# Four residual graph layers with layer norm, attention and adjacency sums

A Trainium2 kernel in raw Bass, and a series of changes to it. Each change is traced through the code, then its result is given.

The kernel sends x through four residual layers: each centres and rectifies x, scales it, and mixes its rows by a masked softmax (layer 0), by query-key attention (layer 1) or by the adjacency matrix (layers 2 and 3). Five engine queues run step loops over blocks of 128 rows, and only semaphore counts order them. Operands are split into a high and a low half (`h_parts`, `hT`, `tT`), the tensor engine sums their products in the eight banks of `ps`, and the scalar and vector engines drain the banks. `NB` is 11: three chunks allow 9 to 12, the counts in `wait_hi` fit only an odd number of blocks, and with 9 `scores(0, [1])` would wait for a block whose `turn_h` is issued after it. `BPC` is 4 and `T_STEP` is 9.

## The inputs

The reference program's inputs, by name, type and shape:

~~~text
x: float32 [1354, 256]
adj: float32 [1354, 1354]
L0_gnn_W_node: float32 [256, 256]
L0_gnn_b_node: float32 [256]
L0_gnn_K: float32 [4, 256, 256]
L0_gnn_A_self: float32 [4, 256]
L0_gnn_A_neigh: float32 [4, 256]
L1_gnn_Wq: float32 [256, 256]
L1_gnn_bq: float32 [256]
L1_gnn_Wk: float32 [256, 256]
L1_gnn_bk: float32 [256]
L1_gnn_Wv: float32 [256, 256]
L1_gnn_bv: float32 [256]
L2_gnn_t: float32 [1]
L2_gnn_weight: float32 [256, 256]
L3_gnn_W: float32 [256, 256]
L3_gnn_b: float32 [256]
~~~

## The kernel

This version passes the check below. Parts that the changes do not touch are left out, as marked.

~~~python
from contextlib import ExitStack
import concourse.bass as bass
from concourse import mybir
F32 = mybir.dt.float32
F16 = mybir.dt.float16
ALU = mybir.AluOpType
ACT = mybir.ActivationFunctionType
AX = mybir.AxisListType
P = 128
BANK = 512
NEG = 1.0e10
LN_EPS = 1e-5
DEG_EPS = 1e-8
H_SCALE = 1024.0
T_SCALE = 0.5
W_SCALE = 256.0
LN2_15 = 10.397207708399179
NODE_HEADS = 4
def build(nc, x_in, adj, w_node, b_node, k_heads, wq, bq, wk, wv, bv, t_in, w2, w3, b3, out):
    N, D = x_in.shape
    NB = -(-N // P)
    LAST = N - (NB - 1) * P
    DT = D // P
    CHUNKS = [(c, min(BANK, N - c)) for c in range(0, N, BANK)]
    BPC = BANK // P
    NCH = len(CHUNKS)
    S_UNIT = H_SCALE * T_SCALE * float(D) ** 0.5
    L0_TURN_Y, L0_FIN, L0_HT = 2, 3, 5
    T_STEP = BPC + L0_HT
    T_BANKS = [(2, 5)] + [(6, 7)] * (NCH - 1)
    LOADS = [(0, 5), (5, NB - 1), (NB - 1, NB)]
    RING = 4
    assert NCH == 3 and DT == 2 and LAST > 64
    def rows(b):
        return LAST if b == NB - 1 else P
    def cols(b):
        return slice(b * P, b * P + rows(b))
    ctx = ExitStack()
    with ctx:
        def sb(name, shape, dt=F32):
            return ctx.enter_context(nc.sbuf_tensor(name, shape, dt))
        def sem(name):
            return ctx.enter_context(nc.semaphore(name))
# ... lines 44 to 111 left out
        ps = ctx.enter_context(nc.psum_tensor("ps", [P, 8, BANK], F32))
        ps_flat = ps[:, :, :].rearrange("p a b -> p (a b)")
        ps16 = ps_flat.bitcast(F16)
        TRIPLES = (0, 3 * BANK)
# ... lines 116 to 178 left out
        t_mm = sem("t_mm")
        t32_ready = sem("t32_ready")
        tThi_ready = sem("tThi_ready")
        tTlo_ready = sem("tTlo_ready")
        scores_mm = sem("scores_mm")
        logits_ready = max_ready
        big_mm = sem("big_mm")
        big_out = sem("big_out")
        big_out_act = sem("big_out_act")
        stored = sem("stored")
        block = ctx.enter_context(nc.Block())
        def adj_landed(eng, m):
            eng.wait_ge(adj_loaded[m % 3], 16 * (m // 3 + 1))
        def load_of(b):
            return [k for k, (a, z) in enumerate(LOADS) if a <= b < z][0]
        def centred_of(n):
            return centred0[:, n, :] if n < NB else centred[:, n % RING, :]
        def wait_centred(eng, n):
            if n < NB and n % 2 == 0:
                eng.wait_ge(centred0_act, n // 2 + 1)
            else:
                eng.wait_ge(centred_ready, n // 2 + 1 if n < NB else NB // 2 + n - NB + 1)
        def wait_hi(eng, n):
            if n < NB and n % 2:
                eng.wait_ge(hi0_pool, n // 2 + 1)
            else:
                eng.wait_ge(hi_ready, n // 2 + 1 if n < NB else NB // 2 + n - NB + 2)
        def dram_rows(t, b):
            return t[b * P:b * P + rows(b), :]
        @block.sync
        def _(sp):
            def tiles(t):
                return t.rearrange("(e p) f -> p e f", p=P)
            def column(v, e):
                return v[e * P:(e + 1) * P].rearrange("(p a) -> p a", a=1)
            def load_weights_early():
                for name, w in (("w_node", w_node), ("wv", wv), ("w3", w3)):
                    sp.dma_start(square[name], tiles(w)).then_inc(w_loaded[name], 16)
                sp.dma_start(kh_raw.rearrange("p h e f -> p (h e) f"),
                             k_heads.rearrange("h (e p) f -> p (h e) f", p=P)).then_inc(w_loaded["k"], 16)
                for e in range(DT):
                    sp.dma_start(bnode[:, e:e + 1], column(b_node, e)).then_inc(w_loaded["bnode"], 16)
            def load_weights():
                for name, w in (("wq", wq), ("wk", wk)):
                    sp.dma_start(square[name], tiles(w)).then_inc(w_loaded[name], 16)
                for e in range(DT):
                    sp.dma_start(bq_col[:, e:e + 1], column(bq, e)).then_inc(w_loaded["bq"], 16)
                sp.dma_start(w_fin[:, 2], tiles(w2)).then_inc(w_loaded["w2"], 16)
                for name, to, v, n in (("t", ts, t_in, 1), ("bv", bv_all, bv, D), ("b3", b3_all, b3, D)):
                    sp.dma_start(to[:, :], v.rearrange("(a n) -> a n", a=1).to_broadcast([P, n])
                                 ).then_inc(w_loaded[name], 16)
            for i, (a, z) in enumerate(LOADS[:-1]):
                sp.dma_start(x[:, a:z, :], x_in[a * P:z * P, :].rearrange("(b p) d -> p b d", p=P)
# ... lines 232 to 252 left out
        def _(pool):
# ... lines 254 to 292 left out
            def prepare_weights():
                pool.wait_ge(w_loaded["k"], 16)
                g.tensor_tensor(k_sum, kh_raw[:, 0], kh_raw[:, 1], ALU.add).then_inc(ksum_ready, 1)
                g.tensor_tensor(kh_raw[:, 2], kh_raw[:, 2], kh_raw[:, 3], ALU.add).then_inc(ksum_ready, 1)
                pool.wait_ge(ksum_ready, 2)
                g.tensor_tensor(k_sum, k_sum, kh_raw[:, 2], ALU.add).then_inc(ksum_ready, 1)
                pool.wait_ge(ksum_ready, 3)
                g.tensor_scalar(k_sum, k_sum, 1.0 / NODE_HEADS, 1.0 / H_SCALE, ALU.mult, ALU.mult
                                ).then_inc(ksum_ready, 1)
                pool.wait_ge(w_loaded["bnode"], 16 * DT)
                for e in range(DT):
                    g.tensor_scalar(bnode_wide[:, e, :], ones[:, :], bnode[:, e:e + 1], H_SCALE,
                                    ALU.mult, ALU.mult).then_inc(bwide_ready, 1)
                for k, (which, ready, count) in enumerate(((1, wt_ready, 2), (0, wprod_ready, 1))):
                    pool.wait_ge(ready, count)
                    g.tensor_scalar(cut[:, which, 0], cut32[which], 1.0, 1.0, ALU.mult, ALU.mult
                                    ).then_inc(cut_hi_ready, 1)
                    pool.wait_ge(cut_hi_ready, k + 1)
                    g.tensor_tensor(cut[:, which, 1], cut32[which], cut[:, which, 0], ALU.subtract
                                    ).then_inc(cut_lo_ready, 1)
                pool.wait_ge(w_loaded["t"], 16)
                g.tensor_scalar(one_minus_t[:, :], ts[:, :], -1.0, 1.0, ALU.mult, ALU.add).then_inc(omt_ready, 1)
            for k, (a, z) in enumerate(LOADS):
                r = rows(a)
                pool.wait_ge(mv_ready, z)
                g.tensor_scalar(minus_mean[0:r, a:z], mean_var[0:r, a:z, 0], -1.0, 1.0, ALU.mult, ALU.mult
                                ).then_inc(mmean_ready, 1)
                g.tensor_scalar(var_eps[0:r, a:z], mean_var[0:r, a:z, 1], H_SCALE ** -2, LN_EPS * H_SCALE ** -2,
                                ALU.mult, ALU.add).then_inc(ve0_ready, 1)
                pool.wait_ge(ve0_ready, k + 1)
                g.tensor_tensor(rstd[0:r, a:z], var_eps[0:r, a:z], minus_half[0:r, 0:z - a], ALU.pow
                                ).then_inc(rstd0_ready, 1)
            for b in range(1, NB, 2):
                wait_centred(pool, b)
                g.tensor_scalar(h_parts[:, 0, b, 0, :], centred_of(b), rstd[:, b:b + 1], 1.0,
                                ALU.mult, ALU.mult).then_inc(hi0_pool, 1)
            prepare_weights()
            for s in range(NB + L0_HT + 1):
# ... lines 331 to 336 left out
            def scale_adj(b):
                adj_landed(pool, NB + b)
                if b >= 2:
                    pool.wait_ge(logits_ready, NB + b - 1)
                g.tensor_scalar(adj_scaled[0:rows(b), b % 2, :], adj_rows[0:rows(b), (NB + b) % 3, :],
                                2.0, S_UNIT, ALU.mult, ALU.mult).then_inc(adj_scaled_ready, 1)
            def add_bias(layer, b, bias):
                r = rows(b)
                wait_centred(pool, layer * NB + b)
                g.tensor_tensor(x[0:r, b, :], x[0:r, b, :], bias[0:r, :], ALU.add).then_inc(xb_ready, 1)
            pool.wait_ge(w_loaded["bv"], 16)
            pool.wait_ge(x_added, NB)
            scale_adj(0)
            scale_adj(1)
# ... lines 351 to 358 left out
                    add_bias(1, s, bv_all)
            for b in range(NB):
                r = rows(b)
                pool.wait_ge(deg_ready, b + 1)
                g.tensor_scalar(deg_eps[0:r, b:b + 1], deg[0:r, b:b + 1], 1.0, DEG_EPS, ALU.mult, ALU.add
                                ).then_inc(dege_ready, 1)
                pool.wait_ge(dege_ready, b + 1)
                g.tensor_tensor(dis[0:r, b:b + 1], deg_eps[0:r, b:b + 1], minus_half[0:r, 0:1], ALU.pow
                                ).then_inc(dis_ready, 1)
            pool.wait_ge(w_loaded["b3"], 16)
            for b in range(NB):
                ln_scale(3 * NB + b)
            for b in range(NB):
                add_bias(3, b, b3_all)
        @block.scalar
        def _(act):
            s_ = nc.scalar
            def ln_hi(n):
                layer, b = divmod(n, NB)
                r = rows(b)
                wait_centred(act, n)
                if layer:
                    act.wait_ge(rstd_ready, n - NB + 1)
                else:
                    act.wait_ge(rstd0_ready, load_of(b) + 1)
                if layer >= 2:
                    act.wait_ge(y_mm, NB * (layer - 1))
                s_.activation(h_parts[0:r, layer % 2, b, 0, :], centred_of(n)[0:r, :], ACT.Copy,
                              scale=rstd[0:r, n:n + 1]).then_inc(hi_ready, 1)
            def exp0(b):
                r = rows(b)
# ... lines 390 to 393 left out
                s_.activation(p_hi[0:r, b % 2, :], adj_rows[0:r, b % 3, :], ACT.Exp, bias=shift[0:r, b:b + 1],
                              scale=NEG, accum_out=den[0:r, b:b + 1]).then_inc(exp_ready, 1)
            def out_pT0(b):
                act.wait_ge(p_turned, b + 1)
                if b >= 2:
                    act.wait_ge(y_mm, b - 1)
                s_.activation(pT[:, b % 2, 0:NB * P].rearrange("p (j i) -> p j i", j=NB)[:, :, 0:rows(b)],
                              ps_turned[b % 2][:, 0:NB, 0:rows(b)], ACT.Copy).then_inc(pT_ready, 1)
            def degree(b):
                r = rows(b)
# ... lines 404 to 410 left out
            def out_adjT(b):
                act.wait_ge(adj_turned, b + 1)
                if b == 0:
                    act.wait_ge(lo_ready, NB)
                src = ps_turned[(b + 1) % 2]
                s_.activation(adjT[:, 0:NB - 1, cols(b)], src[:, 0:NB - 1, 0:rows(b)], ACT.Copy)
                s_.activation(adjT[0:LAST, NB - 1, cols(b)], src[0:LAST, NB - 1, 0:rows(b)], ACT.Copy
                              ).then_inc(adjT_ready, 1)
            def out_y(n):
                r = rows(n % NB)
                act.wait_ge(y_mm, n + 1)
                act.wait_ge(rden_ready, n + 1)
                if n >= 2:
                    act.wait_ge(y_turned, n - 1)
                to = y_rows[0:r, n % 2, :] if n < NB else y16[0:r, n % 2, 0, :]
                s_.activation(to, ps_y[0:r, :], ACT.Copy, scale=rden[0:r, n:n + 1]
                              ).then_inc(y_ready, 1)
            def out_yT(n):
# ... lines 429 to 432 left out
                if n < NB:
                    s_.activation(yT[:, n % 2, :, 0:r], ps_yT[:, :, 0:r], ACT.Copy).then_inc(yT_ready, 1)
                else:
                    s_.activation(yT16[:, n % 2, :, 0:r], ps_yT16[:, :, 0:r], ACT.Copy).then_inc(yT_ready, 1)
            def out_hT(b):
                act.wait_ge(hT_mm, b + 1)
                s_.activation(hT32[:, :, cols(b)], ps[:, 2, 0:DT * P].rearrange("p (d r) -> p d r", d=DT)[:, :, 0:rows(b)],
                              ACT.Copy).then_inc(hT32_ready, 1)
            def hT_hi(b):
                act.wait_ge(hT32_ready, b + 1)
                s_.activation(hT[:, 0, :, cols(b)], hT32[:, :, cols(b)], ACT.Copy).then_inc(hThi_ready, 1)
            def out_t(c):
                a, w = CHUNKS[c]
                for d in range(DT):
                    act.wait_ge(t_mm, DT * c + d + 1)
                    if c:
                        act.wait_ge(tTlo_ready, c)
                    s_.activation(t32[:, d, 0:w], ps[:, T_BANKS[c][d], 0:w], ACT.Identity, bias=mb_qk[:, d:d + 1],
                                  scale=T_SCALE / (H_SCALE * W_SCALE)).then_inc(t32_ready, 1)
            def out_weight(to, bank, done, count, ready, scale=1.0):
                act.wait_ge(done, count)
                s_.activation(to, ps[:, bank, :].rearrange("p (e f) -> p e f", e=DT), ACT.Copy, scale=scale
                              ).then_inc(ready, 1)
            def out_weights(s):
                if s == 0:
                    out_weight(wn_T[:, :, :], 5, wt_mm, 1, wt_ready)
                    out_weight(cut32[1], 2, wt_mm, 2, wt_ready, W_SCALE)
                    out_weight(w_fin[:, 3], 7, wt_mm, 3, wt_ready, 1.0 / H_SCALE)
                if s == 1:
                    out_weight(cut32[0], 2, wprod_mm, 1, wprod_ready, W_SCALE)
                if s == 2:
                    out_weight(w_fin[:, 0], 5, wprod_mm, 2, wprod_ready)
                    act.wait_ge(wprod_mm, 3)
                    s_.activation(bias0[:, :], ps[:, 2, 0:D], ACT.Copy).then_inc(wprod_ready, 1)
                if s == 3:
                    act.wait_ge(wprod_mm, 4)
                    s_.activation(mb_qk[:, :], ps[:, 2, 0:DT], ACT.Copy, scale=T_SCALE).then_inc(wprod_ready, 1)
                if s == 4:
                    act.wait_ge(w_loaded["w2"], 16)
                    s_.activation(w_fin[:, 2], w_fin[:, 2], ACT.Copy, scale=1.0 / H_SCALE).then_inc(w2_ready, 1)
            def ln_centre_act(b):
                r = rows(b)
# ... lines 475 to 489 left out
            for s in range(NB + L0_HT + 1):
# ... lines 491 to 495 left out
                if 1 < s < NB:
                    out_pT0(s)
                if 0 <= s - L0_TURN_Y < NB:
                    out_yT(s - L0_TURN_Y)
                if s == NB:
                    degree(0)
                if 1 <= s - 1 < NB:
                    out_y(s - 1)
                out_weights(s)
                if 0 <= s - L0_FIN < NB:
                    ln_hi(NB + s - L0_FIN)
                if s == T_STEP:
                    out_t(0)
                if 0 <= s - L0_HT < NB:
                    out_hT(s - L0_HT)
                    if s >= NB:
                        hT_hi(s - L0_HT)
                if s == NB + 1:
                    out_adjT(0)
            def exp1(b):
                r = rows(b)
                n = NB + b
                act.wait_ge(shift_ready, n + 1)
                if b >= 2:
                    act.wait_ge(p_turned, n - 1)
                    act.wait_ge(plo_ready, b - 1)
                s_.activation(p_hi[0:r, b % 2, :], logits[0:r, b % 2, :], ACT.Exp, bias=shift[0:r, n:n + 1]
                              ).then_inc(exp_ready, 1)
                s_.activation(p_f32[0:r, b % 2, :], logits[0:r, b % 2, :], ACT.Exp, bias=shift[0:r, n:n + 1],
                              accum_out=den[0:r, n:n + 1]).then_inc(exp32_ready, 1)
            for s in range(NB + 4):
# ... lines 527 to 531 left out
                    ln_hi(2 * NB + s - 4)
                if 1 < s < NB:
                    degree(s)
                if 0 <= s - 3 < NB:
                    out_yT(NB + s - 3)
                if s < NB:
                    exp1(s)
                if s == 1:
                    degree(s)
                if s < NCH - 1:
                    out_t(s + 1)
            act.wait_ge(omt_ready, 1)
            for b in range(NB):
                act.wait_ge(hT_mm, NB + b + 1)
                s_.activation(hT32[:, :, cols(b)],
                              ps[:, 6 + b % 2, 0:DT * P].rearrange("p (d r) -> p d r", d=DT)[:, :, 0:rows(b)],
                              ACT.Copy, scale=one_minus_t[:, 0:1]
                              ).then_inc(hT32_ready, 1)
            for b in range(NB):
                ln_hi(3 * NB + b)
            for c, (a, w) in enumerate(CHUNKS):
                act.wait_ge(big_mm, NCH + c + 1)
                s_.activation(yT_all[:, 1, a:a + w], ps_big[:, 1, a:a + w], ACT.Copy).then_inc(big_out_act, 1)
        @block.vector
        def _(dve):
            v = nc.vector
            def ln_stats(n):
                layer, b = divmod(n, NB)
                r = rows(b)
                if layer == 0:
                    dve.wait_ge(x_loaded[load_of(b)], 16)
                else:
                    dve.wait_ge(x_added, n - NB + 1)
                v.bn_stats(stats[0:r, n, :], x[0:r, b, :]).then_inc(stats_ready, 1)
                if layer:
                    ln_aggr(n)
# ... lines 568 to 571 left out
            def ln_centre(n):
                layer, b = divmod(n, NB)
                r = rows(b)
                dve.wait_ge(mv_ready, n + 1)
                if n >= NB + RING:
                    dve.wait_ge(lo_ready, n - RING + 1)
                v.tensor_scalar(centred_of(n)[0:r, :], x[0:r, b, :], mean_var[0:r, n, 0:1], 0.0,
                                ALU.subtract, ALU.max).then_inc(centred_ready, 1)
            def ln_lo(n):
                layer, b = divmod(n, NB)
                r = rows(b)
                wait_hi(dve, n)
                wait_centred(dve, n)
                if layer >= 2:
                    dve.wait_ge(y_mm, NB * (layer - 1))
                v.scalar_tensor_tensor(out=h_parts[0:r, layer % 2, b, 1, :], in0=centred_of(n)[0:r, :],
                                       scalar=rstd[0:r, n:n + 1], in1=h_parts[0:r, layer % 2, b, 0, :],
                                       op0=ALU.mult, op1=ALU.subtract).then_inc(lo_ready, 1)
            def max0(b):
                r = rows(b)
                adj_landed(dve, b)
                v.tensor_reduce(row_max[0:r, b:b + 1], adj_rows[0:r, b % 3, :], AX.X, ALU.max).then_inc(max_ready, 1)
                dve.wait_ge(max_ready, b + 1)
                v.tensor_scalar(shift[0:r, b:b + 1], row_max[0:r, b:b + 1], -NEG, None, ALU.mult
                                ).then_inc(shift_ready, 1)
# ... lines 597 to 604 left out
            def inverse(n):
                r = rows(n % NB)
                if n < NB:
                    dve.wait_ge(exp_ready, n + 1)
                else:
                    dve.wait_ge(exp32_ready, n - NB + 1)
                v.reciprocal(rden[0:r, n:n + 1], den[0:r, n:n + 1]).then_inc(rden_ready, 1)
            def hT_lo(b):
                dve.wait_ge(hThi_ready, b + 1)
                v.tensor_tensor(hT[:, 1, :, cols(b)], hT32[:, :, cols(b)], hT[:, 0, :, cols(b)],
                                ALU.subtract).then_inc(hTlo_ready, 1)
            def t_lo(c):
                a, w = CHUNKS[c]
                dve.wait_ge(t32_ready, 2 * c + 2)
                dve.wait_ge(tThi_ready, c + 1)
                v.tensor_tensor(tT[:, 1, :, a:a + w], t32[:, :, 0:w], tT[:, 0, :, a:a + w],
                                ALU.subtract).then_inc(tTlo_ready, 1)
            def add0(b):
                r = rows(b)
                dve.wait_ge(fin_mm, b + 1)
                if b == 0:
                    dve.wait_ge(wprod_ready, 3)
                if b >= 2:
                    dve.wait_ge(x_added, b - 1)
                v.tensor_tensor(head_out[0:r, b % 2, :], ps[0:r, 5, 0:D], bias0[0:r, :], ALU.add
                                ).then_inc(head_ready, 1)
                dve.wait_ge(head_ready, b + 1)
                v.scalar_tensor_tensor(out=x[0:r, b, :], in0=head_out[0:r, b % 2, :], scalar=0.0, in1=x[0:r, b, :],
                                       op0=ALU.max, op1=ALU.add).then_inc(x_added, 1)
            for at in TRIPLES:
                v.memset(ps_flat[:, at + (NB - 1) * P // 2:at + NB * P // 2], 0.0).then_inc(ps_cleared, 1)
# ... lines 636 to 644 left out
            max0(1)
            for b in range(5, NB, 2):
                ln_centre(b)
            for b in range(NB):
                ln_lo(b)
            inverse(0)
            for s in range(NB + L0_HT + 1):
                if s < NB - 2:
                    max0(s + 2)
                if 0 <= s - L0_FIN - 1 and s <= NB:
                    ln_lo(NB + s - L0_FIN - 1)
                if 0 <= s - L0_FIN < NB:
                    add0(s - L0_FIN)
                    ln_stats(NB + s - L0_FIN)
                    ln_centre(NB + s - L0_FIN)
                if 0 < s < NB:
                    inverse(s)
                if NB <= s - 1 < NB + L0_HT:
                    hT_lo(s - 1 - L0_HT)
                if NB <= s < NB + L0_FIN:
                    ln_lo(NB + s - L0_FIN)
                if s == T_STEP:
                    t_lo(0)
            def logits_max(b):
                r = rows(b)
                n = NB + b
                dve.wait_ge(scores_mm, b + 1)
                dve.wait_ge(adj_scaled_ready, b + 1)
                if b >= 2:
                    dve.wait_ge(exp32_ready, b - 1)
                v.tensor_tensor_reduce(logits[0:r, b % 2, :], ps_scores[b % 2][0:r, :], adj_scaled[0:r, b % 2, :],
                                       1.0 / S_UNIT, -3.0e38, ALU.add, ALU.max, row_max[0:r, n:n + 1]
                                       ).then_inc(max_ready, 1)
                dve.wait_ge(max_ready, n + 1)
                v.tensor_scalar(shift[0:r, n:n + 1], row_max[0:r, n:n + 1], -1.0, LN2_15, ALU.mult, ALU.add
                                ).then_inc(shift_ready, 1)
# ... lines 681 to 697 left out
            def add1(b):
# ... lines 699 to 701 left out
                v.scalar_tensor_tensor(out=x[0:r, b, :], in0=ps[0:r, 7, 0:D], scalar=1.0 / (H_SCALE * W_SCALE),
                                       in1=x[0:r, b, :], op0=ALU.mult, op1=ALU.add).then_inc(x_added, 1)
            for s in range(NB + 4):
                if 0 <= s - 3 < NB:
                    y_low(s - 3)
                if 0 <= s - 4 < NB:
                    add1(s - 4)
                    ln_stats(2 * NB + s - 4)
                    ln_centre(2 * NB + s - 4)
                if s == 0:
                    logits_max(0)
                    logits_max(1)
                if 2 <= s < NB:
                    logits_max(s)
                if 0 <= s - 4 < NB:
                    ln_lo(2 * NB + s - 4)
                if 0 <= s - 1 < NB:
                    out_pT(NB + s - 1)
                if 0 <= s - 1 < NCH - 1:
                    t_lo(s)
                if s < NB:
                    p_low(s)
                    inverse(NB + s)
            dve.wait_ge(w_loaded["t"], 16)
            dve.wait_ge(hT32_ready, 2 * NB)
            def out_sums2(c):
                a, w = CHUNKS[c]
                dve.wait_ge(big_mm, c + 1)
                for d in range(DT):
                    v.scalar_tensor_tensor(out=yT_all[:, d, a:a + w], in0=ps_big[:, d, a:a + w], scalar=ts[:, 0:1],
                                           in1=hT32[:, d, a:a + w], op0=ALU.mult, op1=ALU.add).then_inc(big_out, 1)
            out_sums2(0)
            out_sums2(1)
            for b in range(NB + 2):
                if b < NB:
                    r = rows(b)
                    dve.wait_ge(fin_mm, 2 * NB + b + 1)
                    v.tensor_tensor(x[0:r, b, :], ps[0:r, 6 + b % 2, 0:D], x[0:r, b, :], ALU.add).then_inc(x_added, 1)
                if b == 0:
                    out_sums2(2)
# ... lines 742 to 746 left out
            for c, (a, w) in enumerate(CHUNKS):
                dve.wait_ge(big_mm, NCH + c + 1)
                v.tensor_copy(yT_all[:, 0, a:a + w], ps_big[:, 0, a:a + w]).then_inc(big_out, 1)
            for b in range(NB):
                r = rows(b)
                dve.wait_ge(fin_mm, 3 * NB + b + 1)
                dve.wait_ge(xb_ready, NB + b + 1)
                v.scalar_tensor_tensor(out=x[0:r, b, :], in0=ps[0:r, 6 + b % 2, 0:D], scalar=dis[0:r, b:b + 1],
                                       in1=x[0:r, b, :], op0=ALU.mult, op1=ALU.add).then_inc(x_added, 1)
        @block.tensor
        def _(pe):
            t = nc.tensor
            def turn_weight(name, bank):
                pe.wait_ge(w_loaded[name], 16)
                for e in range(DT):
                    for d in range(DT):
# ... lines 763 to 770 left out
            def tile_of(w):
                return lambda e, m: w[:, e, m * P:(m + 1) * P]
            def prepare_weights(s):
                if s == 0:
                    turn_weight("w_node", 5)
                    turn_weight("wv", 2)
                    turn_weight("w3", 7)
                if s == 1:
                    pe.wait_ge(wt_ready, 2)
                    pe.wait_ge(w_loaded["wq"], 16)
                    pe.wait_ge(w_loaded["wk"], 16)
                    product([ps[:, 2, d * D:(d + 1) * D] for d in range(DT)], tile_of(square["wq"]),
                            lambda e: square["wk"][:, e, :])
                if s == 2:
                    pe.wait_ge(ksum_ready, 4)
                    product([ps[:, 5, d * D:(d + 1) * D] for d in range(DT)], tile_of(wn_T), lambda e: k_sum[:, e, :])
                    pe.wait_ge(bwide_ready, DT)
                    pe.wait_ge(wprod_ready, 1)
                    product([ps[:, 2, 0:D]], lambda e, m: bnode_wide[:, e, :], lambda e: k_sum[:, e, :])
                if s == 3:
                    pe.wait_ge(wprod_ready, 3)
                    pe.wait_ge(w_loaded["bq"], 16 * DT)
                    product([ps[:, 2, d:d + 1] for d in range(DT)], tile_of(square["wk"]),
                            lambda e: bq_col[:, e:e + 1])
            def turn(dst, src, b, at):
                r = rows(b)
                for j in range(NB):
                    last = t.transpose(dst[0:rows(j), at + j, 0:r], src[0:r, cols(j)],
                                       ident16[0:r, 0:r])
                return last
# ... lines 801 to 805 left out
            def turn_adj(b):
                if b == 0:
                    pe.wait_ge(pT_ready, NB - 1)
                elif b < NB - 1:
                    pe.wait_ge(logits_ready, NB + b + 2)
                else:
                    pe.wait_ge(pT_ready, 2 * NB - 1)
                pe.wait_ge(deg_ready, b + 1)
                turn(ps_turned[(b + 1) % 2], adj16[:, b % 2, :], b, 0).then_inc(adj_turned, 1)
            def weigh(n):
                layer, b = divmod(n, NB)
                r = rows(b)
                pe.wait_ge(pT_ready, n + 1)
                if n:
                    pe.wait_ge(y_ready, n)
                if n > NB:
                    pe.wait_ge(ylo_ready, n - NB)
                if n == NB:
                    pe.wait_ge(lo_ready, 2 * NB)
                    pe.wait_ge(t32_ready, DT * NCH)
                terms = [(0, 0), (0, 1)] + [(1, 0)] * layer
                for j in range(NB):
                    if n == 0:
                        pe.wait_ge(lo_ready, j + 1)
                    for k, (pp, hp) in enumerate(terms):
                        tile = pT[0:rows(j), n % 2, (pp * NB + j) * P:(pp * NB + j) * P + r]
                        last = t.matmul(ps_y[0:r, :], tile, h_parts[0:rows(j), layer % 2, j, hp, :],
                                        start=(j == 0 and k == 0), stop=(j == NB - 1 and k == len(terms) - 1))
                last.then_inc(y_mm, 1)
            def turn_y(n):
                r = rows(n % NB)
                pe.wait_ge(y_ready, n + 1)
                if n >= NB + 1:
                    pe.wait_ge(x_added, n)
                elif n:
                    pe.wait_ge(yT_ready, n)
                else:
                    pe.wait_ge(wt_ready, 3)
                if n < NB:
                    for d in range(DT):
                        last = t.transpose(ps_yT[:, d, 0:r], y_rows[0:r, n % 2, d * P:(d + 1) * P], ident32[0:r, 0:r])
                else:
                    pe.wait_ge(ylo_ready, n - NB + 1)
                    for part in range(2):
                        for d in range(DT):
                            last = t.transpose(ps_yT16[:, part * DT + d, 0:r],
                                               y16[0:r, n % 2, part, d * P:(d + 1) * P], ident16[0:r, 0:r])
                last.then_inc(y_turned, 1)
            def final(n, bank, left):
                layer, b = divmod(n, NB)
                r = rows(b)
                for d in range(DT):
                    last = t.matmul(ps[0:r, bank, 0:D], left(d), w_fin[:, layer, d, :],
                                    start=(d == 0), stop=(d == DT - 1))
                last.then_inc(fin_mm, 1)
            def final_att(n, bank):
                pe.wait_ge(yT_ready, n + 1)
                if n == 0:
                    pe.wait_ge(wprod_ready, 2)
                if bank == 5 and n:
                    pe.wait_ge(head_ready, n)
                    if n + L0_FIN > T_STEP:
                        pe.wait_ge(t32_ready, DT)
                if n < NB:
                    final(n, bank, lambda d: yT[:, n % 2, d, 0:rows(n % NB)])
                    return
                r = rows(n % NB)
                if n == NB:
                    pe.wait_ge(cut_lo_ready, 1)
                terms = [(d, yp, wp) for d in range(DT) for yp, wp in ((0, 0), (0, 1), (1, 0))]
                for k, (d, yp, wp) in enumerate(terms):
                    last = t.matmul(ps[0:r, bank, 0:D], yT16[:, n % 2, yp * DT + d, 0:r], wv_T[:, wp, d, :],
                                    start=(k == 0), stop=(k == len(terms) - 1))
                last.then_inc(fin_mm, 1)
            def turn_h(n, bank):
                layer, b = divmod(n, NB)
                r = rows(b)
                pe.wait_ge(lo_ready, n + 1)
                for d in range(DT):
                    for part in range(2):
                        last = t.matmul(ps[:, bank, d * P:d * P + r],
                                        h_parts[0:r, layer % 2, b, part, d * P:(d + 1) * P],
                                        ident16[0:r, 0:r], start=(part == 0), stop=(part == 1))
                last.then_inc(hT_mm, 1)
            def make_t(c, halves=range(DT)):
                a, w = CHUNKS[c]
                last_block = min((c + 1) * BPC, NB)
                pe.wait_ge(hTlo_ready, last_block)
                pe.wait_ge(cut_lo_ready, 2)
                pe.wait_ge(head_ready, min(last_block + L0_HT - L0_FIN + 1, NB))
                if c:
                    pe.wait_ge(yT_ready, NB)
                for m in halves:
                    if c > 1:
                        pe.wait_ge(t32_ready, DT * (c - 1) + m + 1)
                    terms = [(d, mp, hp) for d in range(DT) for mp, hp in ((0, 0), (0, 1), (1, 0))]
                    for k, (d, mp, hp) in enumerate(terms):
                        last = t.matmul(ps[:, T_BANKS[c][m], 0:w], m_qk[:, mp, d, m * P:(m + 1) * P],
                                        hT[:, hp, d, a:a + w], start=(k == 0), stop=(k == len(terms) - 1))
                    last.then_inc(t_mm, 1)
            def scores(b, chunks):
                r = rows(b)
                pe.wait_ge(pT_ready, NB if b == 0 else NB + b - 1)
                if b == 0 and NCH - 1 in chunks:
                    pe.wait_ge(hT32_ready, NB)
                if b == 1:
                    pe.wait_ge(adjT_ready, 1)
                    if NCH - 1 in chunks:
                        pe.wait_ge(head_ready, NB)
                pe.wait_ge(tTlo_ready, b // BPC + 1)
                for c in chunks:
                    a, w = CHUNKS[c]
                    if b <= 1:
                        pe.wait_ge(hTlo_ready, min((c + 1) * BPC, NB))
                    terms = [(d, tp, hp) for d in range(DT) for tp, hp in ((0, 0), (0, 1), (1, 0))]
                    for k, (d, tp, hp) in enumerate(terms):
                        last = t.matmul(ps[0:r, 3 * (b % 2) + c, 0:w], tT[:, tp, d, cols(b)], hT[:, hp, d, a:a + w],
                                        start=(k == 0), stop=(k == len(terms) - 1))
                if NCH - 1 in chunks:
                    last.then_inc(scores_mm, 1)
            def gather(layer, j):
                par, r = layer % 2, rows(j)
                if layer == 2 and j == 0:
                    pe.wait_ge(logits_ready, 2 * NB)
                    pe.wait_ge(pT_ready, 2 * NB)
                    pe.wait_ge(adjT_ready, NB)
                pe.wait_ge(lo_ready, layer * NB + j + 1)
                if j < NB - 1:
                    for d in range(DT):
                        for part in range(2):
                            left = h_parts[0:r, par, j, part, d * P:(d + 1) * P]
                            for a, w in CHUNKS:
                                t.matmul(ps_big[:, d, a:a + w], left, adjT[0:r, j, a:a + w],
                                         start=(j == 0 and part == 0), stop=False)
                    return
                for a, w in CHUNKS:
                    for d in range(DT):
                        for part in range(2):
                            left = h_parts[0:r, par, j, part, d * P:(d + 1) * P]
                            last = t.matmul(ps_big[:, d, a:a + w], left, adjT[0:r, j, a:a + w],
                                            start=False, stop=(part == 1))
                    last.then_inc(big_mm, 1)
            pe.wait_ge(ident_ready, 4)
            pe.wait_ge(ps_cleared, 2)
            for s in range(NB + L0_HT + 1):
# ... lines 951 to 955 left out
                    turn0(s)
                if s == 0:
                    prepare_weights(0)
                if 0 <= s - L0_TURN_Y < NB:
                    turn_y(s - L0_TURN_Y)
                if 2 <= s - 1 < NB:
                    weigh(s - 1)
                if s:
                    prepare_weights(s)
                if s == T_STEP:
                    make_t(0)
                if s == NB + 1:
                    turn_adj(0)
                if s == NB + 2:
                    scores(0, [0])
                if s == NB + 3:
                    scores(0, [1])
                b = s - L0_HT
                if 0 <= b < NB:
                    if b == 0:
                        pe.wait_ge(wprod_ready, 4)
                    else:
                        pe.wait_ge(hT32_ready, b)
                        if s >= T_STEP:
                            pe.wait_ge(t32_ready, 1)
                    turn_h(NB + b, 2)
                if s == NB + 2:
                    scores(1, [0])
                if s == NB + 4:
                    scores(1, [1])
            def turn1(b):
                n = NB + b
                if b:
                    pe.wait_ge(adjT_ready, b)
                pe.wait_ge(exp_ready, n + 1)
                turn(ps_turned[b % 2], p_hi[:, b % 2, :], b, 0)
                pe.wait_ge(plo_ready, b + 1)
                turn(ps_turned[b % 2], p_lo[:, b % 2, :], b, NB).then_inc(p_turned, 1)
            for s in range(NB + 4):
                if 0 <= s - 4 < NB:
                    final_att(NB + s - 4, 7)
                if s == 0:
                    scores(0, [NCH - 1])
                    scores(1, [NCH - 1])
                    make_t(1)
                if 2 <= s < NB:
                    scores(s, range(NCH))
                if 0 <= s - 1 < NB:
                    turn1(s - 1)
                if s == 1:
                    make_t(2)
                if s <= NB:
                    if 0 <= s - 3:
                        turn_y(NB + s - 3)
                    if 0 <= s - 2:
                        weigh(NB + s - 2)
                if s == NB + 1:
                    weigh(NB + s - 2)
                    turn_y(NB + s - 3)
                    gather(2, 0)
                if s == NB + 2:
                    gather(2, 1)
                    turn_y(NB + s - 3)
                    gather(2, 2)
                if 1 <= s - 1 < NB:
                    turn_adj(s - 1)
            for j in range(NB):
                if j == 1:
                    pe.wait_ge(x_added, 2 * NB)
                if j >= 2:
                    pe.wait_ge(hT32_ready, NB + j - 1)
                turn_h(2 * NB + j, 6 + j % 2)
                if j % 2 and 3 + j // 2 < NB:
                    gather(2, 3 + j // 2)
            for j in range(3 + NB // 2, NB):
                gather(2, j)
            def final_big(layer, b):
                c = b // BPC
                if layer == 2:
                    pe.wait_ge(big_out, DT * (c + 1))
                    if b == 0:
                        pe.wait_ge(w2_ready, 1)
                else:
                    pe.wait_ge(big_out, DT * NCH + c + 1)
                    pe.wait_ge(big_out_act, c + 1)
                if b >= 2:
                    pe.wait_ge(x_added, layer * NB + b - 1)
                final(layer * NB + b, 6 + b % 2, lambda d: yT_all[:, d, cols(b)])
            nxt = 5
            for b in range(nxt):
                final_big(2, b)
            pe.wait_ge(big_out, DT * NCH)
            for j in range(NB):
                gather(3, j)
                for b in range(nxt, min(nxt + 2, NB)):
                    final_big(2, b)
                nxt += 2
            pe.wait_ge(x_added, 3 * NB)
            for b in range(NB):
                final_big(3, b)
INS = ["x", "adj", "L0_gnn_W_node", "L0_gnn_b_node", "L0_gnn_K", "L1_gnn_Wq", "L1_gnn_bq", "L1_gnn_Wk",
       "L1_gnn_Wv", "L1_gnn_bv", "L2_gnn_t", "L2_gnn_weight", "L3_gnn_W", "L3_gnn_b"]
def kernel(**inputs):
# ... lines 1059 to 1063 left out
    for name in INS:
        a = np.ascontiguousarray(inputs[name])
        arrays[f"in_{name}"] = a
        args.append(nc.dram_tensor(f"in_{name}", a.shape, mybir.dt.from_np(a.dtype), kind="ExternalInput").ap())
    args.append(nc.dram_tensor("out_x", inputs["x"].shape, F32, kind="ExternalOutput").ap())
# ... lines 1069 to 1072 left out
~~~

## The check

Each version is built for the chip and then run in the instruction-level simulator with its race detector on. The run must end, and the outputs must be finite and agree with the reference within bounds. A version can fail by a data race (a PSUM bank conflict among them), a semaphore race, a deadlock, NaN or inf, wrong values, a read of memory that it has not written, or a refusal by the build. The simulator fills memory that was never written with NaN and refuses most reads of bytes that still belong to an earlier tile.

## Change 1, to the kernel above

~~~diff
--- before.py
+++ after.py
@@ -27,7 +27,7 @@
     S_UNIT = H_SCALE * T_SCALE * float(D) ** 0.5
     L0_TURN_Y, L0_FIN, L0_HT = 2, 3, 5
     T_STEP = BPC + L0_HT
-    T_BANKS = [(2, 5)] + [(6, 7)] * (NCH - 1)
+    T_BANKS = [(5, 2)] + [(6, 7)] * (NCH - 1)
     LOADS = [(0, 5), (5, NB - 1), (NB - 1, NB)]
     RING = 4
     assert NCH == 3 and DT == 2 and LAST > 64
@@ -440,6 +440,7 @@
                               ACT.Copy).then_inc(hT32_ready, 1)
             def hT_hi(b):
                 act.wait_ge(hT32_ready, b + 1)
+                act.wait_ge(hTlo_ready, NB - L0_HT)
                 s_.activation(hT[:, 0, :, cols(b)], hT32[:, :, cols(b)], ACT.Copy).then_inc(hThi_ready, 1)
             def out_t(c):
                 a, w = CHUNKS[c]
@@ -502,16 +503,18 @@
                 if 1 <= s - 1 < NB:
                     out_y(s - 1)
                 out_weights(s)
-                if 0 <= s - L0_FIN < NB:
+                if s < NB and 0 <= s - L0_FIN:
                     ln_hi(NB + s - L0_FIN)
-                if s == T_STEP:
-                    out_t(0)
                 if 0 <= s - L0_HT < NB:
                     out_hT(s - L0_HT)
                     if s >= NB:
                         hT_hi(s - L0_HT)
+                if s == T_STEP:
+                    out_t(0)
                 if s == NB + 1:
                     out_adjT(0)
+                if NB <= s < NB + L0_FIN:
+                    ln_hi(NB + s - L0_FIN)
             def exp1(b):
                 r = rows(b)
                 n = NB + b
@@ -663,7 +666,7 @@
                     hT_lo(s - 1 - L0_HT)
                 if NB <= s < NB + L0_FIN:
                     ln_lo(NB + s - L0_FIN)
-                if s == T_STEP:
+                if s == T_STEP + 1:
                     t_lo(0)
             def logits_max(b):
                 r = rows(b)
@@ -865,7 +868,7 @@
                 if bank == 5 and n:
                     pe.wait_ge(head_ready, n)
                     if n + L0_FIN > T_STEP:
-                        pe.wait_ge(t32_ready, DT)
+                        pe.wait_ge(t32_ready, 1)
                 if n < NB:
                     final(n, bank, lambda d: yT[:, n % 2, d, 0:rows(n % NB)])
                     return
@@ -887,7 +890,7 @@
                                         h_parts[0:r, layer % 2, b, part, d * P:(d + 1) * P],
                                         ident16[0:r, 0:r], start=(part == 0), stop=(part == 1))
                 last.then_inc(hT_mm, 1)
-            def make_t(c, halves=range(DT)):
+            def make_t(c):
                 a, w = CHUNKS[c]
                 last_block = min((c + 1) * BPC, NB)
                 pe.wait_ge(hTlo_ready, last_block)
@@ -895,7 +898,9 @@
                 pe.wait_ge(head_ready, min(last_block + L0_HT - L0_FIN + 1, NB))
                 if c:
                     pe.wait_ge(yT_ready, NB)
-                for m in halves:
+                for m in range(DT):
+                    if c == 0 and m == 1:
+                        pe.wait_ge(hT32_ready, T_STEP - L0_HT + 1)
                     if c > 1:
                         pe.wait_ge(t32_ready, DT * (c - 1) + m + 1)
                     terms = [(d, mp, hp) for d in range(DT) for mp, hp in ((0, 0), (0, 1), (1, 0))]
@@ -962,8 +967,6 @@
                     weigh(s - 1)
                 if s:
                     prepare_weights(s)
-                if s == T_STEP:
-                    make_t(0)
                 if s == NB + 1:
                     turn_adj(0)
                 if s == NB + 2:
@@ -976,9 +979,11 @@
                         pe.wait_ge(wprod_ready, 4)
                     else:
                         pe.wait_ge(hT32_ready, b)
-                        if s >= T_STEP:
-                            pe.wait_ge(t32_ready, 1)
+                        if s > T_STEP:
+                            pe.wait_ge(t32_ready, DT)
                     turn_h(NB + b, 2)
+                if s == T_STEP:
+                    make_t(0)
                 if s == NB + 2:
                     scores(1, [0])
                 if s == NB + 4:
@@ -989,6 +994,8 @@
                     pe.wait_ge(adjT_ready, b)
                 pe.wait_ge(exp_ready, n + 1)
                 turn(ps_turned[b % 2], p_hi[:, b % 2, :], b, 0)
+                if b == 0:
+                    make_t(2)
                 pe.wait_ge(plo_ready, b + 1)
                 turn(ps_turned[b % 2], p_lo[:, b % 2, :], b, NB).then_inc(p_turned, 1)
             for s in range(NB + 4):
@@ -1002,8 +1009,6 @@
                     scores(s, range(NCH))
                 if 0 <= s - 1 < NB:
                     turn1(s - 1)
-                if s == 1:
-                    make_t(2)
                 if s <= NB:
                     if 0 <= s - 3:
                         turn_y(NB + s - 3)
~~~

The change swaps chunk 0's banks in `T_BANKS`, runs `make_t(0)` after `turn_h` and `out_t(0)` after `out_hT`, adjusts their waits, delays `ln_hi` and `t_lo(0)`, and moves `make_t(2)` into `turn1`. Two things are to be checked: whether banks 2 and 5 are each drained before their next PE write, and whether `hT_hi` increments `hThi_ready` only after the earlier blocks' increments.

`make_t(0)` is issued in step 9, after `turn_h(NB + 4, 2)`. Its half 0 goes to bank 5 once `head_ready` is min(4 + 5 - 3 + 1, 11) = 7, so `add0` has read blocks 0 to 6 there. Half 1 goes to bank 2 once `hT32_ready` is 5, the increment of `out_hT(4)`, which the scalar queue issues ahead of `out_t(0)`. `out_t(0)` reads bank 5 for `t32_ready` 1 and bank 2 for 2. `final_att` waits for 1 from `n` 7, and `turn_h` waits for `DT` from step 10, so each bank is drained before its next writer.

`hT_hi` runs only for `s >= NB`, on blocks 6 to 10, and first waits for `hTlo_ready` 6. `hT_lo` also covers blocks 6 to 10 and needs `hThi_ready` 7, so it supplies none of those six counts. They stand for the low halves of blocks 0 to 5, each computed from its high half. The seventh increment of `hThi_ready` therefore follows the six earlier ones.

Verdict: it passes the check.

Result: the version passed the check.

## Change 2, on top of change 1

~~~diff
--- before.py
+++ after.py
@@ -185,6 +185,8 @@
         big_mm = sem("big_mm")
         big_out = sem("big_out")
         big_out_act = sem("big_out_act")
+        scaled_ready = sem("scaled_ready")
+        big_out_pool = sem("big_out_pool")
         stored = sem("stored")
         block = ctx.enter_context(nc.Block())
         def adj_landed(eng, m):
@@ -365,6 +367,11 @@
                 pool.wait_ge(dege_ready, b + 1)
                 g.tensor_tensor(dis[0:r, b:b + 1], deg_eps[0:r, b:b + 1], minus_half[0:r, 0:1], ALU.pow
                                 ).then_inc(dis_ready, 1)
+            pool.wait_ge(hT32_ready, 2 * NB)
+            for c, (a, w) in enumerate(CHUNKS[1:]):
+                pool.wait_ge(scaled_ready, c + 1)
+                g.tensor_tensor(yT_all[:, 1, a:a + w], yT_all[:, 1, a:a + w], hT32[:, 1, a:a + w], ALU.add
+                                ).then_inc(big_out_pool, 1)
             pool.wait_ge(w_loaded["b3"], 16)
             for b in range(NB):
                 ln_scale(3 * NB + b)
@@ -541,8 +548,8 @@
                     exp1(s)
                 if s == 1:
                     degree(s)
-                if s < NCH - 1:
-                    out_t(s + 1)
+                if s == 1:
+                    out_t(2)
             act.wait_ge(omt_ready, 1)
             for b in range(NB):
                 act.wait_ge(hT_mm, NB + b + 1)
@@ -550,6 +557,11 @@
                               ps[:, 6 + b % 2, 0:DT * P].rearrange("p (d r) -> p d r", d=DT)[:, :, 0:rows(b)],
                               ACT.Copy, scale=one_minus_t[:, 0:1]
                               ).then_inc(hT32_ready, 1)
+            act.wait_ge(w_loaded["t"], 16)
+            for c, (a, w) in enumerate(CHUNKS[1:]):
+                act.wait_ge(big_mm, c + 2)
+                s_.activation(yT_all[:, 1, a:a + w], ps_big[:, 1, a:a + w], ACT.Copy, scale=ts[:, 0:1]
+                              ).then_inc(scaled_ready, 1)
             for b in range(NB):
                 ln_hi(3 * NB + b)
             for c, (a, w) in enumerate(CHUNKS):
@@ -654,18 +666,16 @@
             for s in range(NB + L0_HT + 1):
                 if s < NB - 2:
                     max0(s + 2)
-                if 0 <= s - L0_FIN - 1 and s <= NB:
-                    ln_lo(NB + s - L0_FIN - 1)
                 if 0 <= s - L0_FIN < NB:
                     add0(s - L0_FIN)
                     ln_stats(NB + s - L0_FIN)
                     ln_centre(NB + s - L0_FIN)
                 if 0 < s < NB:
                     inverse(s)
-                if NB <= s - 1 < NB + L0_HT:
-                    hT_lo(s - 1 - L0_HT)
-                if NB <= s < NB + L0_FIN:
-                    ln_lo(NB + s - L0_FIN)
+                if 0 <= s - L0_FIN - 1 < NB:
+                    ln_lo(NB + s - L0_FIN - 1)
+                if NB <= s < NB + L0_HT:
+                    hT_lo(s - L0_HT)
                 if s == T_STEP + 1:
                     t_lo(0)
             def logits_max(b):
@@ -714,6 +724,12 @@
                 if s == 0:
                     logits_max(0)
                     logits_max(1)
+                    a, w = CHUNKS[1]
+                    for d in range(DT):
+                        dve.wait_ge(t_mm, DT + d + 1)
+                        dve.wait_ge(tTlo_ready, 1)
+                        v.tensor_scalar(t32[:, d, 0:w], ps[:, T_BANKS[1][d], 0:w], T_SCALE / (H_SCALE * W_SCALE),
+                                        mb_qk[:, d:d + 1], ALU.mult, ALU.add).then_inc(t32_ready, 1)
                 if 2 <= s < NB:
                     logits_max(s)
                 if 0 <= s - 4 < NB:
@@ -730,7 +746,7 @@
             def out_sums2(c):
                 a, w = CHUNKS[c]
                 dve.wait_ge(big_mm, c + 1)
-                for d in range(DT):
+                for d in range(DT if c == 0 else 1):
                     v.scalar_tensor_tensor(out=yT_all[:, d, a:a + w], in0=ps_big[:, d, a:a + w], scalar=ts[:, 0:1],
                                            in1=hT32[:, d, a:a + w], op0=ALU.mult, op1=ALU.add).then_inc(big_out, 1)
             out_sums2(0)
@@ -1007,13 +1023,14 @@
                     make_t(1)
                 if 2 <= s < NB:
                     scores(s, range(NCH))
+                if s == NB:
+                    turn_y(NB + s - 3)
                 if 0 <= s - 1 < NB:
                     turn1(s - 1)
-                if s <= NB:
-                    if 0 <= s - 3:
-                        turn_y(NB + s - 3)
-                    if 0 <= s - 2:
-                        weigh(NB + s - 2)
+                if 0 <= s - 3 and s < NB:
+                    turn_y(NB + s - 3)
+                if 0 <= s - 2 and s <= NB:
+                    weigh(NB + s - 2)
                 if s == NB + 1:
                     weigh(NB + s - 2)
                     turn_y(NB + s - 3)
@@ -1030,18 +1047,20 @@
                 if j >= 2:
                     pe.wait_ge(hT32_ready, NB + j - 1)
                 turn_h(2 * NB + j, 6 + j % 2)
-                if j % 2 and 3 + j // 2 < NB:
+                if j % 2 == 0 and 3 + j // 2 < NB:
                     gather(2, 3 + j // 2)
-            for j in range(3 + NB // 2, NB):
+            for j in range(3 + (NB + 1) // 2, NB):
                 gather(2, j)
             def final_big(layer, b):
                 c = b // BPC
                 if layer == 2:
-                    pe.wait_ge(big_out, DT * (c + 1))
+                    pe.wait_ge(big_out, DT + c)
+                    if c:
+                        pe.wait_ge(big_out_pool, c)
                     if b == 0:
                         pe.wait_ge(w2_ready, 1)
                 else:
-                    pe.wait_ge(big_out, DT * NCH + c + 1)
+                    pe.wait_ge(big_out, DT + NCH - 1 + c + 1)
                     pe.wait_ge(big_out_act, c + 1)
                 if b >= 2:
                     pe.wait_ge(x_added, layer * NB + b - 1)
@@ -1049,7 +1068,8 @@
             nxt = 5
             for b in range(nxt):
                 final_big(2, b)
-            pe.wait_ge(big_out, DT * NCH)
+            pe.wait_ge(big_out, DT + NCH - 1)
+            pe.wait_ge(scaled_ready, NCH - 1)
             for j in range(NB):
                 gather(3, j)
                 for b in range(nxt, min(nxt + 2, NB)):
~~~

The change moves chunk 1's `t32` and part of the `yT_all` sums between engines, adds `scaled_ready` and `big_out_pool`, and reorders `ln_lo`, `hT_lo`, `turn_y` and `gather`. Two things are to be checked: whether writes of `t32` and increments of `t32_ready` stay ordered across both engines, and whether the waits in `final_big` and before `gather(3, j)` cover every `yT_all` write and `ps_big` read.

`out_t(0)` leaves `t32_ready` at 2. The vector loop writes chunk 1 after `tTlo_ready` 1, so after `t_lo(0)`, which waited for that 2 and for `tThi_ready` 1. It adds counts 3 and 4 as it drains banks 6 and 7. `out_t(2)` waits for `tTlo_ready` 2, which `t_lo(1)` gives after `t32_ready` 4. Writes and counts thus run scalar, vector, scalar, and 3 and 4 release the halves of `make_t(2)`.

`big_out` now rises by 2, 1 and 1, which is `DT + c` = 2, 3, 4. For chunks 1 and 2 half 1 passes through the scalar engine (`scaled_ready`) and then Pool (`big_out_pool`), and `final_big` also waits for `big_out_pool` at `c`. For layer 2 `ps_big` is read four times by the vector engine and twice by the scalar engine; `big_out` 4 and `scaled_ready` 2 precede `gather(3, j)`.

The layer 3 copies make `big_out` 5 to 7, matching the new count. They need `big_mm` from `gather(3, NB - 1)`, issued after every `final_big(2, b)`, so they overwrite no unread sum.

Verdict: it passes the check.

Result: the version passed the check.

## Change 3, on top of change 1

~~~diff
--- before.py
+++ after.py
@@ -868,7 +868,7 @@
                 if bank == 5 and n:
                     pe.wait_ge(head_ready, n)
                     if n + L0_FIN > T_STEP:
-                        pe.wait_ge(t32_ready, 1)
+                        pe.wait_ge(t32_ready, DT)
                 if n < NB:
                     final(n, bank, lambda d: yT[:, n % 2, d, 0:rows(n % NB)])
                     return
~~~

The change raises the `t32_ready` count for which `final_att` waits, on bank 5 past `T_STEP`, from 1 to `DT`. Two things are to be checked: whether `out_t(0)` can make both increments without any PE work queued behind that wait, and whether the count includes the read of bank 5 that must precede the overwrite by `final_att`.

The wait applies where `n + L0_FIN > T_STEP`, so from `n` 7. `make_t(0)` in step 9 needs `head_ready` 7, which `add0(0)` to `add0(6)` give from `fin_mm` 1 to 7; the `final_att` calls behind those have `n` up to 6 and skip the wait. `turn_h(NB + 4, 2)` and both halves of `make_t(0)` belong to step 9. Half 1 waits for `hT32_ready` 5, and `out_hT(4)`, ahead of `out_t(0)` on the scalar queue, gives it once that `turn_h` has raised `hT_mm` to 5. `t_mm` therefore reaches 2, and `out_t(0)` makes both increments with no matmul queued behind the new count.

`T_BANKS[0]` is `(5, 2)`. `out_t(0)` reads bank 5 with `d` 0 and raises `t32_ready` to 1, then reads bank 2 with `d` 1 and raises it to 2. `out_t(1)` cannot add to these: it needs `t_mm` 3, from `make_t(1)` in the next loop. A count of 2 therefore includes the read of bank 5 that the overwrite must follow.

Verdict: it passes the check.

Result: the version passed the check.

## Change 4, on top of change 1

~~~diff
--- before.py
+++ after.py
@@ -27,7 +27,7 @@
     S_UNIT = H_SCALE * T_SCALE * float(D) ** 0.5
     L0_TURN_Y, L0_FIN, L0_HT = 2, 3, 5
     T_STEP = BPC + L0_HT
-    T_BANKS = [(5, 2)] + [(6, 7)] * (NCH - 1)
+    T_BANKS = [(2, 5)] + [(6, 7)] * (NCH - 1)
     LOADS = [(0, 5), (5, NB - 1), (NB - 1, NB)]
     RING = 4
     assert NCH == 3 and DT == 2 and LAST > 64
~~~

The change puts chunk 0's entry of `T_BANKS` back to `(2, 5)` and leaves the order and waits of `make_t`, `turn_h`, `out_t` and `final_att` as they are. Two things are to be checked: whether `out_hT` has read bank 2 before the first half of `make_t(0)` overwrites it, and whether `t32_ready` at 1 tells `final_att` that bank 5 is drained.

In step 9 the tensor queue issues `turn_h(NB + 4, 2)`, which puts block 4 into bank 2, and then `make_t(0)`, whose half 0 now also goes to bank 2. `out_hT(4)` reads the bank after `hT_mm` 5 and raises `hT32_ready` to 5. Ahead of half 0 the tensor queue has waited for `hT32_ready` 4, `hTlo_ready` 4, `cut_lo_ready` 2 and `head_ready` 7. These speak of blocks 0 to 3, of the weights and of reads of bank 5. The wait for `hT32_ready` 5 stands under `if c == 0 and m == 1:`, ahead of the half that goes to bank 5. Half 0 can therefore write bank 2 while `out_hT(4)` reads it. The Trainium skill's page "PSUM — Partial Sum Buffer" says that the hardware does not arbitrate such a pair: it raises an error, and reads can return wrong data.

`out_t(0)` now makes `t32_ready` 1 from bank 2 and 2 from bank 5. `final_att` from `n` 7 waits only for 1, so bank 5 is not shown drained. This second fault lies past step 9, after the first.

Verdict: it fails with a data race.

Result: the version failed with a data race.

~~~text
PsumBankConflict: PSUM bank conflict (core 0): Activation READ(ps) and the earlier PE WRITE(ps) both use PSUM bank 2, partitions 0-31, and nothing orders them: the earlier instruction is PE instruction #388 and engine Activation is only synchronized with PE instructions through #384. Two engines may not access one 2048-byte PSUM bank within the same 32-partition quadrant at the same time, reads included and whether or not their bytes overlap (here partitions 0-127 on PE and 0-127 on Activation): the bank is one single-ported RAM per partition and the hardware does not arbitrate. On trn2 the NEFF runs to completion and NRT reports TRAINIUM_NC_ERROR_TYPE_PSUM_COLLISION (NRT_EXEC_COMPLETED_WITH_ERR, code 1004), a colliding read can return corrupted data and a colliding Activation or DVE write is mostly dropped; measured for every pairing of a PE write, an Activation read or write and a DVE read or write in one block, clean across quadrants and across banks. Order the two with a semaphore wait, or put them on different banks. (neuron-cc's scheduler fences such pairs, in a pass concourse does not run; Tile serializes the accesses to each PSUM bank.)
[cut]
~~~

## Change 5, to the kernel above

~~~diff
--- before.py
+++ after.py
@@ -27,7 +27,7 @@
     S_UNIT = H_SCALE * T_SCALE * float(D) ** 0.5
     L0_TURN_Y, L0_FIN, L0_HT = 2, 3, 5
     T_STEP = BPC + L0_HT
-    T_BANKS = [(2, 5)] + [(6, 7)] * (NCH - 1)
+    T_BANKS = [(5, 2)] + [(6, 7)] * (NCH - 1)
     LOADS = [(0, 5), (5, NB - 1), (NB - 1, NB)]
     RING = 4
     assert NCH == 3 and DT == 2 and LAST > 64
@@ -651,19 +651,17 @@
             for s in range(NB + L0_HT + 1):
                 if s < NB - 2:
                     max0(s + 2)
-                if 0 <= s - L0_FIN - 1 and s <= NB:
-                    ln_lo(NB + s - L0_FIN - 1)
                 if 0 <= s - L0_FIN < NB:
                     add0(s - L0_FIN)
                     ln_stats(NB + s - L0_FIN)
                     ln_centre(NB + s - L0_FIN)
                 if 0 < s < NB:
                     inverse(s)
-                if NB <= s - 1 < NB + L0_HT:
-                    hT_lo(s - 1 - L0_HT)
-                if NB <= s < NB + L0_FIN:
-                    ln_lo(NB + s - L0_FIN)
-                if s == T_STEP:
+                if 0 <= s - L0_FIN - 1 < NB:
+                    ln_lo(NB + s - L0_FIN - 1)
+                if NB <= s < NB + L0_HT:
+                    hT_lo(s - L0_HT)
+                if s == T_STEP + 1:
                     t_lo(0)
             def logits_max(b):
                 r = rows(b)
@@ -711,6 +709,12 @@
                 if s == 0:
                     logits_max(0)
                     logits_max(1)
+                    a, w = CHUNKS[1]
+                    for d in range(DT):
+                        dve.wait_ge(t_mm, DT + d + 1)
+                        dve.wait_ge(tTlo_ready, 1)
+                        v.tensor_scalar(t32[:, d, 0:w], ps[:, T_BANKS[1][d], 0:w], T_SCALE / (H_SCALE * W_SCALE),
+                                        mb_qk[:, d:d + 1], ALU.mult, ALU.add).then_inc(t32_ready, 1)
                 if 2 <= s < NB:
                     logits_max(s)
                 if 0 <= s - 4 < NB:
@@ -962,8 +966,6 @@
                     weigh(s - 1)
                 if s:
                     prepare_weights(s)
-                if s == T_STEP:
-                    make_t(0)
                 if s == NB + 1:
                     turn_adj(0)
                 if s == NB + 2:
@@ -976,9 +978,11 @@
                         pe.wait_ge(wprod_ready, 4)
                     else:
                         pe.wait_ge(hT32_ready, b)
-                        if s >= T_STEP:
-                            pe.wait_ge(t32_ready, 1)
+                        if s > T_STEP:
+                            pe.wait_ge(t32_ready, DT)
                     turn_h(NB + b, 2)
+                if s == T_STEP:
+                    make_t(0)
                 if s == NB + 2:
                     scores(1, [0])
                 if s == NB + 4:
@@ -989,6 +993,8 @@
                     pe.wait_ge(adjT_ready, b)
                 pe.wait_ge(exp_ready, n + 1)
                 turn(ps_turned[b % 2], p_hi[:, b % 2, :], b, 0)
+                if b == 0:
+                    make_t(2)
                 pe.wait_ge(plo_ready, b + 1)
                 turn(ps_turned[b % 2], p_lo[:, b % 2, :], b, NB).then_inc(p_turned, 1)
             for s in range(NB + 4):
@@ -1002,8 +1008,6 @@
                     scores(s, range(NCH))
                 if 0 <= s - 1 < NB:
                     turn1(s - 1)
-                if s == 1:
-                    make_t(2)
                 if s <= NB:
                     if 0 <= s - 3:
                         turn_y(NB + s - 3)
~~~

The change swaps chunk 0's banks, runs `make_t(0)` after `turn_h`, moves `make_t(2)` into `turn1`, reorders `ln_lo`, `hT_lo` and `t_lo(0)`, and adds a vector evacuation of chunk 1 into `t32`. Two things are to be checked: whether `out_hT` reads bank 2 before `make_t(0)` overwrites it, and whether each chunk of `t32` has one writer and `DT` increments of `t32_ready`.

In scalar step 9 `out_t(0)` still stands ahead of `out_hT(4)`. The tensor queue now issues `turn_h(NB + 4, 2)` first and then `make_t(0)`, whose half 1 goes to bank 2 with no wait for `hT32_ready` 5. `out_t(0)` waits for `t_mm` 2, so half 1 is in bank 2 before it finishes. The skill's page "TensorE: Matmul & The Clock Gate" calls the scalar queue strict FIFO, so `out_hT(4)` reads bank 2 only afterwards. It copies the raw product of half 1 into block 4 of `hT32`, not the turned `h`.

That product carries `H_SCALE` times `W_SCALE`, 262144, which `out_t` divides out and `out_hT` does not. `hT` holds the `F16` split of `hT32`, with a limit of 65504. A product above 0.25 before these scales becomes infinite in the high half, and subtracting it makes the low half infinite too.

`t32` for chunk 1 has two writers, the new vector code and `out_t(1)`, so `t32_ready` ends at 8 and not 6. This second fault belongs to the next loop, after step 9.

Verdict: it produces NaN or inf.

Result: the version produced NaN or inf.

~~~text
NonfiniteError: hT has 32323 nonfinite elements, 98.6419677734375%
~~~

## Change 6, to the kernel above

~~~diff
--- before.py
+++ after.py
@@ -27,7 +27,7 @@
     S_UNIT = H_SCALE * T_SCALE * float(D) ** 0.5
     L0_TURN_Y, L0_FIN, L0_HT = 2, 3, 5
     T_STEP = BPC + L0_HT
-    T_BANKS = [(2, 5)] + [(6, 7)] * (NCH - 1)
+    T_BANKS = [(5, 2)] + [(6, 7)] * (NCH - 1)
     LOADS = [(0, 5), (5, NB - 1), (NB - 1, NB)]
     RING = 4
     assert NCH == 3 and DT == 2 and LAST > 64
@@ -502,7 +502,7 @@
                 if 1 <= s - 1 < NB:
                     out_y(s - 1)
                 out_weights(s)
-                if 0 <= s - L0_FIN < NB:
+                if s < NB and 0 <= s - L0_FIN:
                     ln_hi(NB + s - L0_FIN)
                 if s == T_STEP:
                     out_t(0)
@@ -512,6 +512,8 @@
                         hT_hi(s - L0_HT)
                 if s == NB + 1:
                     out_adjT(0)
+                if NB <= s < NB + L0_FIN:
+                    ln_hi(NB + s - L0_FIN)
             def exp1(b):
                 r = rows(b)
                 n = NB + b
@@ -989,6 +991,8 @@
                     pe.wait_ge(adjT_ready, b)
                 pe.wait_ge(exp_ready, n + 1)
                 turn(ps_turned[b % 2], p_hi[:, b % 2, :], b, 0)
+                if b == 0:
+                    make_t(2)
                 pe.wait_ge(plo_ready, b + 1)
                 turn(ps_turned[b % 2], p_lo[:, b % 2, :], b, NB).then_inc(p_turned, 1)
             for s in range(NB + 4):
@@ -1002,8 +1006,6 @@
                     scores(s, range(NCH))
                 if 0 <= s - 1 < NB:
                     turn1(s - 1)
-                if s == 1:
-                    make_t(2)
                 if s <= NB:
                     if 0 <= s - 3:
                         turn_y(NB + s - 3)
~~~

The change swaps chunk 0's banks in `T_BANKS`, moves `ln_hi` for steps from `NB` on to the step's end, and issues `make_t(2)` inside `turn1(0)`. Two things are to be checked: whether the `t32_ready` count awaited before `turn_h` shows that `out_t(0)` has drained bank 2, and whether `hT_hi` increments `hThi_ready` only after the earlier blocks' increments.

In step 9 `make_t(0)` is still issued ahead of `turn_h(NB + 4, 2)`, and its half 0 now goes to bank 5 and half 1 to bank 2. `out_t(0)` reads bank 5 with `d` 0 and raises `t32_ready` to 1, then waits for `t_mm` 2, reads all 512 columns of bank 2 and raises it to 2. `turn_h` waits for `lo_ready` 16, `hT32_ready` 4 and, under `if s >= T_STEP:`, `t32_ready` 1. That count now speaks of bank 5 alone. `turn_h` can write the first 256 columns of bank 2 while the scalar engine reads them: a collision by the skill's page "PSUM — Partial Sum Buffer", and otherwise `h` read in place of `t`.

`hT_hi(6)`, in step 11, is the seventh increment of `hThi_ready`. The wait of `ln_hi(NB + 8)` for `rstd_ready` 9 has moved behind it. The printed waits still ahead in that step, `y_mm`, `rden_ready`, `y_turned`, `hT_mm` and `hT32_ready`, do not cover the split of block 5. This is a second fault, a race on that semaphore, but step 9 comes first.

Verdict: it fails with a data race.

Result: the version failed with a data race.

~~~text
PsumBankConflict: PSUM bank conflict (core 0): Activation READ(ps) and the earlier PE WRITE(ps) both use PSUM bank 2, partitions 0-31, and nothing orders them: the earlier instruction is PE instruction #396 and engine Activation is only synchronized with PE instructions through #392. Two engines may not access one 2048-byte PSUM bank within the same 32-partition quadrant at the same time, reads included and whether or not their bytes overlap (here partitions 0-127 on PE and 0-127 on Activation): the bank is one single-ported RAM per partition and the hardware does not arbitrate. On trn2 the NEFF runs to completion and NRT reports TRAINIUM_NC_ERROR_TYPE_PSUM_COLLISION (NRT_EXEC_COMPLETED_WITH_ERR, code 1004), a colliding read can return corrupted data and a colliding Activation or DVE write is mostly dropped; measured for every pairing of a PE write, an Activation read or write and a DVE read or write in one block, clean across quadrants and across banks. Order the two with a semaphore wait, or put them on different banks. (neuron-cc's scheduler fences such pairs, in a pass concourse does not run; Tile serializes the accesses to each PSUM bank.)
[cut]
~~~

## Change 7, on top of change 1

~~~diff
--- before.py
+++ after.py
@@ -994,8 +994,6 @@
                     pe.wait_ge(adjT_ready, b)
                 pe.wait_ge(exp_ready, n + 1)
                 turn(ps_turned[b % 2], p_hi[:, b % 2, :], b, 0)
-                if b == 0:
-                    make_t(2)
                 pe.wait_ge(plo_ready, b + 1)
                 turn(ps_turned[b % 2], p_lo[:, b % 2, :], b, NB).then_inc(p_turned, 1)
             for s in range(NB + 4):
@@ -1009,6 +1007,8 @@
                     scores(s, range(NCH))
                 if 0 <= s - 1 < NB:
                     turn1(s - 1)
+                if s == 1:
+                    make_t(2)
                 if s <= NB:
                     if 0 <= s - 3:
                         turn_y(NB + s - 3)
~~~

The change takes `make_t(2)` out of the middle of `turn1(0)` and issues it at step 1 after `turn1` has finished. Two things are to be checked: whether the `plo_ready` wait in `turn1(0)` can be met before `make_t(2)` has run, and whether banks 6 and 7 are drained of chunk 1 before `make_t(2)` and of chunk 2 before `weigh` and `turn_y` reuse them.

`turn1(0)`, in step 1 of the second loop, waits for `plo_ready` 1. The vector queue issues `p_low(0)` in step 0, behind `logits_max(0)` and `logits_max(1)`, whose `scores_mm` 1 and 2 come from tensor step 0. `exp1(0)` runs in scalar step 0, and `out_t(1)` behind it needs `t_mm` 3 and 4 from `make_t(1)`, also step 0. `make_t(2)` raises `t_mm` to 5 and 6. Those counts are awaited by `out_t(2)` in scalar step 1, behind both `exp1(0)` and `exp1(1)`, and its data by `t_lo(2)` in vector step 2. The wait in `turn1(0)` is thus met without `make_t(2)`.

Chunks 1 and 2 both use banks `(6, 7)`. Half `m` of `make_t(2)` waits for `t32_ready` 3 + `m`, which `out_t(1)` makes after reading bank 6 + `m`. `out_t(2)` reads the banks again for counts 5 and 6. In step 1 `s - 2` and `s - 3` are negative, so neither `weigh` nor `turn_y` is issued. `weigh(NB)`, in step 2, waits for `DT * NCH` = 6, and `turn_y(NB)` follows it in step 3. Both find the banks drained.

Verdict: it passes the check.

Result: the version passed the check.
